# A change to a kernel

A Trainium2 kernel in Tile for eight cores. Each change is traced through the code before it is run; then its result is given, and at the end why.

## The inputs

From the reference program:

~~~python
kernel_name = 'mk_seq_preln_d1_jaxref_r8_515cb0'
~~~

The reference program's inputs, by name, type and shape, before any split over the cores:

~~~text
L0_attn_x: bfloat16 [8, 512, 256]
L0_attn_Wq: bfloat16 [256, 256]
L0_attn_bq: bfloat16 [256]
L0_attn_Wk: bfloat16 [64, 256]
L0_attn_bk: bfloat16 [64]
L0_attn_Wv: bfloat16 [64, 256]
L0_attn_bv: bfloat16 [64]
L0_attn_Wo: bfloat16 [256, 256]
L0_attn_bo: bfloat16 [256]
L0_ffn_gate_w: bfloat16 [64, 256]
L0_ffn_gu_w: bfloat16 [64, 128, 256]
L0_ffn_dp_w: bfloat16 [64, 256, 64]
L0_ffn_sh_gate_w: bfloat16 [64, 256]
L0_ffn_sh_up_w: bfloat16 [64, 256]
L0_ffn_sh_down_w: bfloat16 [256, 64]
L0_ffn_sh_gate1_w: bfloat16 [1, 256]
~~~

## The kernel

This version passes the check below.

~~~python
import contextlib
import numpy as np
import ml_dtypes
from concourse import mybir
import concourse.bass as bass
from concourse.libnrt import (
    PhysicalAddress,
    get_dma_mask_from_physical,
    logical_to_physical_core_id,
)
BF = mybir.dt.bfloat16
F32 = mybir.dt.float32
ACT = mybir.ActivationFunctionType
ALU = mybir.AluOpType
AX = mybir.AxisListType
ALL = ("core_a", "core_b", "hbm")
GROUPS = [list(range(8))]
T = 512
NEG = -1e30
def input_shard_spec():
    return {
        "L0_attn_x": (ALL, None, None),
        "L0_ffn_gu_w": (ALL, None, None),
        "L0_ffn_dp_w": (ALL, None, None),
    }
def _consts():
    ident = np.eye(128, dtype=np.float32)
    r = np.arange(128)
    perm = ((r[:, None] // 32 == r[None, :] // 32) & (r[:, None] % 16 == r[None, :] % 16)).astype(np.float32)
    src = np.concatenate([np.arange(16), np.arange(8, 16), np.arange(0, 8)])
    selq = np.zeros((128, 4, 2, 32), np.float32)
    selk = np.zeros((128, 4, 32), np.float32)
    for a in range(32):
        for j in range(4):
            selk[16 * j + src[a], j, a] = 1.0
            for g in range(4):
                if j < 2:
                    selq[64 * j + 16 * g + src[a], g, j, a] = 1.0
    fold = perm * (r[None, :] % 32 < 16)
    kone = (r[:, None] % 32 // 4 == 4).astype(np.float32)
    mask_t = np.where(r[None, :] > r[:, None], NEG, 0.0)
    mats = np.concatenate([ident, perm, selq.reshape(128, 256), selk.reshape(128, 128), mask_t, mask_t.T, fold, kone], 1)
    d = np.arange(8, dtype=np.float32)
    theta = (10000.0 ** (-2.0 * d / 16.0)).astype(np.float32)
    ang = np.arange(1, T + 1, dtype=np.float32)[None, :] * theta[:, None]
    cos = np.cos(ang)
    sin = np.sin(ang)
    cs = np.tile(np.concatenate([cos, cos, -sin, sin], 0), (4, 1))
    b = ml_dtypes.bfloat16
    return mats.astype(b), cs.astype(b)
def kernel(tc, ins, outs):
    nc = tc.nc
    out = outs[0]
    mats_np, cs_np = _consts()
    mats_d = nc.inline_tensor(mats_np, name="kmats")
    cs_d = nc.inline_tensor(cs_np, name="kcs")
    with contextlib.ExitStack() as es:
        pool = es.enter_context(tc.tile_pool(name="sb", bufs=1))
        work = es.enter_context(tc.tile_pool(name="wk", bufs=3))
        psum = es.enter_context(tc.tile_pool(name="ps", bufs=1, space=bass.MemoryType.PSUM))
        dram = es.enter_context(tc.tile_pool(name="dr", bufs=1, space=bass.MemoryType.DRAM))
        ET = mybir.EngineType
        es.enter_context(tc.manual_schedule(engines={ET.PE, ET.Activation, ET.DVE, ET.Pool}))
        def ps_tile(tag, shape, dt=F32):
            return psum.tile(shape, dt, tag=tag, name=tag, bufs={"gu": 3, "S": 3, "av": 1, "acc": 1}[tag])
        x = pool.tile([128, 4, 256], BF, name="x")
        xs = ins["L0_attn_x"].rearrange("o (c p) h -> p (o c) h", p=128)
        mats = pool.tile([128, 1025], BF, name="mats")
        wq_n = pool.tile([128, 2, 256], BF, name="wq_n")
        wkv_n = pool.tile([64, 2, 256], BF, name="wkv_n")
        b_n = pool.tile([128, 3], BF, name="b_n")
        cs = pool.tile([128, T], BF, name="cs")
        gu_n = pool.tile([128, 8, 256], BF, name="gu_n")
        dp_n = pool.tile([128, 2, 8, 64], BF, name="dp_n")
        wo_n = pool.tile([128, 2, 256], BF, name="wo_n")
        gt_n = pool.tile([65, 256], BF, name="gt_n")
        sh_n = pool.tile([128, 256], BF, name="sh_n")
        sd_n = pool.tile([128, 2, 64], BF, name="sd_n")
        bvb = pool.tile([128, 64], BF, name="bvb")
        bob = pool.tile([128, 256], BF, name="bob")
        gus = ins["L0_ffn_gu_w"].rearrange("e i h -> i e h")
        nc.sync.dma_start(out=x[:], in_=xs)
        nc.scalar.dma_start(out=wq_n[:], in_=ins["L0_attn_Wq"].rearrange("(c p) h -> p c h", p=128))
        nc.sync.dma_start(out=mats[:], in_=mats_d[:, :])
        nc.sync.dma_start(out=gu_n[:, 0:4], in_=gus[:, 0:4])
        nc.sync.dma_start(out=gu_n[:, 4:8], in_=gus[:, 4:8])
        nc.scalar.dma_start(out=wkv_n[:, 0], in_=ins["L0_attn_Wk"][:, :])
        nc.scalar.dma_start(out=wkv_n[:, 1], in_=ins["L0_attn_Wv"][:, :])
        for ht in range(2):
            nc.sync.dma_start(
                out=dp_n[:, ht], in_=ins["L0_ffn_dp_w"][:, 128 * ht : 128 * ht + 128].rearrange("e p i -> p e i")
            )
        nc.scalar.dma_start(out=cs[:], in_=cs_d[:, :])
        nc.gpsimd.dma_start(out=b_n[:, 0:2], in_=ins["L0_attn_bq"].rearrange("(c p) -> p c", p=128))
        nc.gpsimd.dma_start(out=b_n[0:64, 2:3], in_=ins["L0_attn_bk"][:].unsqueeze(1))
        nc.gpsimd.dma_start(out=bvb[:], in_=ins["L0_attn_bv"][:].partition_broadcast(128))
        nc.sync.dma_start(out=wo_n[:], in_=ins["L0_attn_Wo"].rearrange("(c p) h -> p c h", p=128))
        nc.sync.dma_start(out=bob[:], in_=ins["L0_attn_bo"][:].partition_broadcast(128))
        nc.sync.dma_start(out=gt_n[0:64], in_=ins["L0_ffn_gate_w"][:, :])
        nc.sync.dma_start(out=gt_n[64:65], in_=ins["L0_ffn_sh_gate1_w"][:, :])
        nc.sync.dma_start(out=sh_n[0:64], in_=ins["L0_ffn_sh_gate_w"][:, :])
        nc.sync.dma_start(out=sh_n[64:128], in_=ins["L0_ffn_sh_up_w"][:, :])
        nc.sync.dma_start(out=sd_n[:], in_=ins["L0_ffn_sh_down_w"].rearrange("(two p) i -> p two i", two=2))
        land = pool.tile([128, 8, 4, 256], BF, name="land")
        nc.vector.memset(land[:].rearrange("p a b c -> p (a b c)"), 0.0)
        mhalf = pool.tile([128, 1], F32, name="mhalf")
        nc.gpsimd.memset(mhalf[:], -0.5)
        va = pool.tile([128, 4, 4, 17], BF, name="va")
        nc.gpsimd.memset(va[:, :, :, 16:17], 1.0)
        ident = mats[:, 0:128]
        perm = mats[:, 128:256]
        selq = mats[:, 256:512]
        selk = mats[0:64, 512:640]
        late_q = mats[:, 640:768]
        late_k = mats[:, 768:896]
        fold = mats[:, 896:1024]
        kone = pool.tile([128, 1], F32, name="kone")
        mps = [pool.tile([128, 532], BF, name=f"mp{i}") for i in range(2)]
        for t in mps:
            nc.gpsimd.memset(t[:], 0.0)
        def transpose(dst_ps, src, k):
            nc.tensor.transpose(dst_ps, src, ident[0:k, 0:k])
        wg_m = [pool.tile([128, 1024], BF, name=f"wg_m{i}") for i in range(2)]
        wd_m = pool.tile([128, 1024], BF, name="wd_m")
        wg = [pool.tile([128, 8, 1024], BF, name=f"wg{i}") for i in range(2)]
        wd = pool.tile([128, 8, 1024], BF, name="wd")
        cc = es.enter_context(
            tc.collective(replica_groups=GROUPS, shared_outs=[wg[0][:], wg[1][:], wd[:], land[:]], sems=7)
        )
        def bcast(k, dst, src):
            inc = cc.remote_dma_broadcast_einops(dst[:], src[:], remote_sem=cc.sems[k], repeat="R p f -> S p R f")
            cc.wait_inc(cc.sems[k], inc, acquire=[dst[:]])
        def prep_gu(half):
            ps = ps_tile("gu", [128, 2, 2, 2, 2, 64], BF)
            for prl in range(2):
                for kt in range(2):
                    for e2 in range(2):
                        transpose(ps[:, prl, kt, :, e2, :], gu_n[:, 4 * half + 2 * prl + e2, kt * 128 : kt * 128 + 128], 128)
            pf = ps[:].rearrange("p a b c d e -> p (a b c d e)")
            nc.scalar.copy(wg_m[half][:, 0:512], pf[:, 0:512])
            nc.vector.tensor_copy(wg_m[half][:, 512:1024], pf[:, 512:1024])
            bcast(half, wg[half], wg_m[half])
        def prep_dp():
            ps = ps_tile("gu", [128, 4, 2, 128], BF)
            for pr in range(4):
                for tw in range(2):
                    transpose(ps[:, pr, tw], dp_n[:, tw, 2 * pr : 2 * pr + 2].rearrange("p a b -> p (a b)"), 128)
            pf = ps[:].rearrange("p a b c -> p (a b c)")
            nc.scalar.copy(wd_m[:, 0:512], pf[:, 0:512])
            nc.vector.tensor_copy(wd_m[:, 512:1024], pf[:, 512:1024])
            bcast(2, wd, wd_m)
        xb = pool.tile([128, 4, 256], F32, name="xb")
        xhT = pool.tile([128, 2, T], BF, name="xhT")
        xh1 = pool.tile([128, 4, 256], BF, name="xh1")
        mv1 = pool.tile([128, 4, 2], F32, name="mv1")
        rs1 = pool.tile([128, 4], F32, name="rs1")
        def ln1_stats():
            for i in range(4):
                st = work.tile([128, 6], F32, name="st")
                nc.vector.bn_stats(st[:], x[:, i])
                nc.vector.bn_aggr(mv1[:, i], st[:])
            ve = work.tile([128, 4], F32, name="ve1", bufs=1)
            nc.vector.tensor_scalar(ve[:], mv1[:, :, 1], 1e-5, None, ALU.add)
            nc.gpsimd.tensor_tensor(rs1[:], ve[:], mhalf[:].to_broadcast([128, 4]), ALU.pow)
        def ln1(i):
            nc.vector.tensor_scalar(xh1[:, i], x[:, i], mv1[:, i, 0:1], rs1[:, i : i + 1], ALU.subtract, ALU.mult)
            ps = ps_tile("S", [128, 2, 128], BF)
            for kt in range(2):
                transpose(ps[:, kt], xh1[:, i, kt * 128 : (kt + 1) * 128], 128)
            nc.scalar.copy(xhT[:, :, i * 128 : (i + 1) * 128], ps[:])
        wqT = pool.tile([128, 2, 4, 128], BF, name="wqT")
        wkvT = pool.tile([128, 2, 192], BF, name="wkvT")
        bqk = pool.tile([128, 5], F32, name="bqk")
        def prep_qkv():
            nc.vector.tensor_copy(kone[:], mats[:, 1024:1025])
            for kt in range(2):
                ps = ps_tile("S", [128, 4, 2, 64])
                for ot in range(2):
                    nc.tensor.matmul(
                        ps[:, :, ot], wq_n[:, ot, kt * 128 : kt * 128 + 128], selq, start=True, stop=True,
                        skip_group_check=True,
                    )
                wf = wqT[:, kt].rearrange("p a b -> p (a b)")
                pf = ps[:].rearrange("p a b c -> p (a b c)")
                if kt == 0:
                    nc.scalar.copy(wf, pf)
                else:
                    nc.vector.tensor_copy(wf, pf)
            ps = ps_tile("av", [128, 2, 192])
            for kt in range(2):
                sl = slice(kt * 128, kt * 128 + 128)
                nc.tensor.matmul(ps[:, kt, 0:128], wkv_n[:, 0, sl], selk, start=True, stop=True, skip_group_check=True)
                nc.tensor.matmul(
                    ps[:, kt, 128:192], wkv_n[:, 1, sl], ident[0:64, 0:64], start=True, stop=True, skip_group_check=True
                )
            nc.scalar.copy(wkvT[:], ps[:])
            ps = ps_tile("acc", [128, 5])
            for g in range(4):
                for ot in range(2):
                    nc.tensor.matmul(
                        ps[64 * ot : 64 * ot + 64, g : g + 1], selq[:, 64 * g : 64 * g + 64], b_n[:, ot : ot + 1],
                        start=True, stop=True, skip_group_check=True,
                    )
            nc.tensor.matmul(ps[:, 4:5], selk, b_n[0:64, 2:3], start=True, stop=True, skip_group_check=True)
            nc.vector.tensor_copy(bqk[:], ps[:])
        qT = pool.tile([128, 4, T], BF, name="qT")
        kT = pool.tile([128, T], BF, name="kT")
        kaug = pool.tile([128, T], BF, name="kaug")
        def qkv(t0, t1):
            n = t1 - t0
            sl = slice(t0, t1)
            ps = ps_tile("S", [128, n])
            for kt in range(2):
                nc.tensor.matmul(ps[:], wkvT[:, kt, 0:128], xhT[:, kt, sl], start=kt == 0, stop=kt == 1)
            k32 = work.tile([128, 384], BF, name="k32")
            nc.vector.scalar_tensor_tensor(k32[:, 0:n], ps[:], bqk[:, 4:5], cs[:, sl], ALU.add, ALU.mult)
            yield
            for g in range(4):
                pq = ps_tile("gu", [128, n])
                for kt in range(2):
                    nc.tensor.matmul(pq[:], wqT[:, kt, g], xhT[:, kt, sl], start=kt == 0, stop=kt == 1)
                nc.vector.scalar_tensor_tensor(qT[:, g, sl], pq[:], bqk[:, g : g + 1], cs[:, sl], ALU.add, ALU.mult)
                yield
            ps2 = ps_tile("S", [128, n])
            nc.tensor.matmul(ps2[:], perm, k32[:, 0:n], start=True, stop=True)
            nc.scalar.copy(kT[:, sl], ps2[:])
            ps2 = ps_tile("S", [128, n])
            nc.tensor.matmul(ps2[:], fold, k32[:, 0:n], start=True, stop=True)
            nc.scalar.activation(kaug[:, sl], ps2[:], ACT.Identity, bias=kone[:])
            for i in range(t0 // 128, t1 // 128):
                pv = ps_tile("S", [128, 64])
                for kt in range(2):
                    nc.tensor.matmul(
                        pv[:], xhT[:, kt, i * 128 : (i + 1) * 128], wkvT[:, kt, 128:192], start=kt == 0, stop=kt == 1
                    )
                nc.vector.tensor_tensor(
                    va[:, i, :, 0:16],
                    pv[:].rearrange("p (j d) -> p j d", j=4),
                    bvb[:].rearrange("p (j d) -> p j d", j=4),
                    ALU.add,
                )
                yield
        wsm = pool.tile([128, 2, 450], BF, name="wsm")
        sdT = pool.tile([64, 256], BF, name="sdT")
        def prep_small():
            ps = ps_tile("acc", [128, 2, 450], BF)
            for kt in range(2):
                sl = slice(kt * 128, (kt + 1) * 128)
                for ot in range(2):
                    transpose(ps[:, kt, ot * 128 : (ot + 1) * 128], wo_n[:, ot, sl], 128)
                transpose(ps[:, kt, 256:384], sh_n[:, sl], 128)
                transpose(ps[:, kt, 384:449], gt_n[:, sl], 65)
            nc.scalar.copy(wsm[:, :, 0:449], ps[:, :, 0:449])
            ps = ps_tile("S", [64, 2, 128], BF)
            for tw in range(2):
                transpose(ps[:, tw], sd_n[:, tw], 128)
            nc.vector.tensor_copy(sdT[:], ps[:].rearrange("p a b -> p (a b)"))
        woT = wsm[:, :, 0:256]
        shT = wsm[:, :, 256:384]
        gtT = wsm[:, :, 384:449]
        avs = {}
        def attention(i):
            q_sl = slice(i * 128, (i + 1) * 128)
            L = (i + 1) * 128
            nh = (4, 2, 1, 1)[i]
            mx = work.tile([128, 16], F32, name="mx", bufs=2)
            order = [(g, j) for g in range(0, 4, nh) for j in range(4)]
            for b0 in range(0, len(order), 3):
                batch = [(g, j, ps_tile("S", [128, nh, L])) for g, j in order[b0 : b0 + 3]]
                for h in range(nh):
                    for g, j, S in batch:
                        rows = slice(32 * j, 32 * j + 32)
                        nc.tensor.matmul(
                            S[:, h], qT[rows, g + h, q_sl], kT[rows, 0:L], start=h == 0, stop=False,
                            skip_group_check=True,
                        )
                for g, j, S in batch:
                    nc.tensor.matmul(
                        S[:, :, i * 128 : L], late_k, ident.unsqueeze(1).to_broadcast([128, nh, 128]),
                        start=False, stop=True, skip_group_check=True,
                    )
                    nc.vector.tensor_reduce(mx[:, 4 * j + g : 4 * j + g + nh], S[:], AX.X, ALU.max)
                yield
            mp = mps[i % 2]
            nc.vector.tensor_scalar(
                mp[:, 16:532].rearrange("p (g r) -> p g r", r=129)[:, :, 0:128:32],
                mx[:].rearrange("p (j g) -> p g j", g=4), -1.0, None, ALU.mult,
            )
            pm = ps_tile("S", [128, 4, 128])
            nc.tensor.matmul(pm[:], fold, qT[:, :, q_sl], start=True, stop=False, skip_group_check=True)
            for g in range(4):
                nc.tensor.matmul(
                    pm[:, g], mp[:, g * 128 : (g + 1) * 128], ident, start=False, stop=g == 3, skip_group_check=True
                )
            qaug = work.tile([128, 4, 128], BF, name="qaug", bufs=2)
            nc.scalar.copy(qaug[:], pm[:])
            yield
            av = ps_tile("av", [128, 16, 17])
            avs[i] = av
            PT = work.tile([128, 4, 4, 4, 128], BF, name="PT", bufs=2)
            def weigh(kt, j):
                for g in range(4):
                    nc.tensor.matmul(
                        av[:, 4 * j + g], PT[:, kt, j, g], va[:, kt, j],
                        start=(kt == i and j == 0 and g == 0), stop=(kt == 0), skip_group_check=True,
                    )
            prev = []
            units = [(kt, j) for kt in range(i, -1, -1) for j in range(4)]
            for b0 in range(0, len(units), 3):
                batch = [(kt, j, ps_tile("S", [128, 4, 128])) for kt, j in units[b0 : b0 + 3]]
                for kt, j, S in batch:
                    rows = slice(32 * j, 32 * j + 32)
                    nc.tensor.matmul(
                        S[:], kaug[rows, kt * 128 : (kt + 1) * 128], qaug[rows], start=True, stop=kt != i,
                        skip_group_check=True,
                    )
                for kt, j, S in batch:
                    if kt == i:
                        nc.tensor.matmul(
                            S[:], late_q, ident.unsqueeze(1).to_broadcast([128, 4, 128]),
                            start=False, stop=True, skip_group_check=True,
                        )
                    nc.scalar.activation(PT[:, kt, j], S[:], ACT.Exp, scale=0.25)
                for p in prev:
                    weigh(*p)
                prev = units[b0 : b0 + 3]
                yield
            for p in prev:
                weigh(*p)
        x1 = pool.tile([128, 4, 256], F32, name="x1")
        x2T = pool.tile([128, 2, T], BF, name="x2T")
        wTd = dram.tile([4, 66, 128], BF, name="wTd")
        wb = {}
        def post(i, wscale):
            av = avs[i]
            rl = work.tile([128, 16], F32, name="rl")
            nc.vector.reciprocal(rl[:], av[:, :, 16])
            y = work.tile([128, 16, 16], BF, name="y")
            nc.vector.tensor_tensor(y[:], av[:, :, 0:16], rl[:].unsqueeze(2).to_broadcast([128, 16, 16]), ALU.mult)
            pt = ps_tile("S", [128, 2, 128], BF)
            yf = y[:].rearrange("p a b -> p (a b)")
            for c in range(2):
                transpose(pt[:, c], yf[:, c * 128 : (c + 1) * 128], 128)
            yT = work.tile([128, 2, 128], BF, name="yT")
            nc.scalar.copy(yT[:], pt[:])
            yield
            po = ps_tile("S", [128, 256])
            for c in range(2):
                nc.tensor.matmul(po[:], yT[:, c], woT[:, c], start=c == 0, stop=c == 1)
            nc.vector.tensor_tensor(x1[:, i], po[:], xb[:, i], ALU.add)
            xh = work.tile([128, 256], BF, name="xh")
            st = work.tile([128, 6], F32, name="st")
            nc.vector.bn_stats(st[:], x1[:, i])
            mv = work.tile([128, 2], F32, name="mv")
            nc.vector.bn_aggr(mv[:], st[:])
            ve = work.tile([128, 1], F32, name="ve")
            nc.vector.tensor_scalar(ve[:], mv[:, 1:2], 1e-5, None, ALU.add)
            rs = work.tile([128, 1], F32, name="rs")
            nc.gpsimd.tensor_tensor(rs[:], ve[:], mhalf[:], ALU.pow)
            yield
            nc.vector.tensor_scalar(xh[:], x1[:, i], mv[:, 0:1], rs[:], ALU.subtract, ALU.mult)
            yield
            pt = ps_tile("S", [128, 2, 128], BF)
            for c in range(2):
                transpose(pt[:, c], xh[:, c * 128 : (c + 1) * 128], 128)
            nc.scalar.copy(x2T[:, :, i * 128 : (i + 1) * 128], pt[:])
            yield
            pl = ps_tile("S", [128, 65])
            for c in range(2):
                nc.tensor.matmul(pl[:], x2T[:, c, i * 128 : (i + 1) * 128], gtT[:, c], start=c == 0, stop=c == 1)
            lg = work.tile([128, 65], F32, name="lg")
            nc.vector.tensor_copy(lg[:], pl[:])
            yield
            m8 = work.tile([128, 8], F32, name="m8")
            nc.vector.max(m8[:], lg[:, 0:64])
            nb = work.tile([128, 1], F32, name="nb1")
            nc.vector.tensor_scalar(nb[:], m8[:, 0:1], -1.0, None, ALU.mult)
            ex = work.tile([128, 64], F32, name="ex")
            nc.scalar.activation(ex[:], lg[:, 0:64], ACT.Exp, bias=nb[:], scale=1.0)
            sg = work.tile([128, 1], F32, name="sg")
            nc.scalar.activation(sg[:], lg[:, 64:65], ACT.Exp, scale=-1.0)
            yield
            mr = work.tile([128, 64], F32, name="mr")
            nc.vector.match_replace(mr[:], m8[:], lg[:, 0:64], 3e38)
            sel = work.tile([128, 64], F32, name="sel")
            sm = work.tile([128, 2], F32, name="sm")
            nc.vector.scalar_tensor_tensor(sel[:], mr[:], 3e38, ex[:], ALU.is_ge, ALU.mult, accum_out=sm[:, 0:1])
            nc.vector.tensor_scalar(sm[:, 1:2], sg[:], 1.0, None, ALU.add)
            rsm = work.tile([128, 2], F32, name="rsm")
            nc.vector.reciprocal(rsm[:], sm[:])
            w = work.tile([128, 65], BF, name="w")
            nc.vector.tensor_scalar(
                w[:, 0:64].rearrange("p (e2 pr) -> p pr e2", e2=2),
                sel[:].rearrange("p (pr e2) -> p pr e2", e2=2),
                rsm[:, 0:1], wscale, ALU.mult, ALU.mult,
            )
            nc.vector.tensor_scalar(w[:, 64:65], rsm[:, 1:2], wscale, None, ALU.mult)
            yield
            pw = ps_tile("S", [65, 128], BF)
            nc.tensor.transpose(pw[:], w[:], ident)
            wT = work.tile([65, 128], BF, name="wT")
            nc.scalar.copy(wT[:], pw[:])
            nc.sync.dma_start(out=wTd[i, 0:65], in_=wT[:])
            wbi = work.tile([128, 32, 128], BF, name="wb", bufs=2)
            wbs = work.tile([64, 128], BF, name="wbs", bufs=2)
            wb[i] = (wbi, wbs)
            for e2 in range(2):
                nc.sync.dma_start(
                    out=wbi[64 * e2 : 64 * e2 + 64].rearrange("p a b -> p (a b)"),
                    in_=wTd[i, 32 * e2 : 32 * e2 + 32].rearrange("a b -> (a b)").partition_broadcast(64),
                )
            nc.sync.dma_start(out=wbs[:], in_=wTd[i, 64].partition_broadcast(64))
        res = pool.tile([128, 4, 256], BF, name="res")
        def experts(i, tanh):
            sl = slice(i * 128, (i + 1) * 128)
            wbi, wbs = wb[i]
            acc = ps_tile("acc", [128, 256])
            groups = [(8, 0)] + [(rp, h) for h in range(2) for rp in range(4)]
            pend = []
            def down(gi, t3):
                rp, h = groups[gi]
                P, n = (64, 1) if rp == 8 else (128, 4)
                for q in range(n):
                    if rp == 8:
                        rw = sdT[:]
                    else:
                        r, pr = 2 * rp + q // 2, 2 * h + q % 2
                        rw = wd[:, r, 256 * pr : 256 * pr + 256]
                    nc.tensor.matmul(
                        acc[:], t3[0:P, q], rw, start=(gi == 0 and q == 0), stop=(gi == 8 and q == n - 1),
                        skip_group_check=True,
                    )
            for gi, (rp, h) in enumerate(groups):
                shared = rp == 8
                P, n = (64, 1) if shared else (128, 4)
                bank = []
                for ty in range(2):
                    ps = ps_tile("gu", [128, 4, 128])
                    bank.append(ps)
                    for q in range(n):
                        for kt in range(2):
                            if shared:
                                lw = shT[:, kt, ty * 64 : ty * 64 + 64]
                            else:
                                r, prl = 2 * rp + q // 2, q % 2
                                o = ((prl * 2 + kt) * 2 + ty) * 128
                                lw = wg[h][:, r, o : o + 128]
                            nc.tensor.matmul(
                                ps[0:P, q], lw, x2T[:, kt, sl], start=kt == 0, stop=kt == 1, skip_group_check=True
                            )
                gp, up = bank[0][0:P, 0:n], bank[1][0:P, 0:n]
                if shared:
                    wt = wbs[:].unsqueeze(1)
                    view = lambda t: t[0:P, 0:n]
                else:
                    wt = wbi[:].rearrange("p (r h q) t -> p r h q t", r=8, h=2)[:, 2 * rp : 2 * rp + 2, h]
                    view = lambda t: t[:].rearrange("p (a b) t -> p a b t", a=2)
                t2 = work.tile([128, 4, 128], BF, name="t2", bufs=6)
                t3 = work.tile([128, 4, 128], BF, name="t3", bufs=4)
                s = work.tile([128, 4, 128], BF, name="s", bufs=4)
                if tanh:
                    th = work.tile([128, 4, 128], BF, name="th", bufs=3)
                    nc.scalar.activation(th[0:P, 0:n], gp, ACT.Tanh, scale=0.5)
                    nc.vector.scalar_tensor_tensor(s[0:P, 0:n], th[0:P, 0:n], 1.0, gp, ALU.add, ALU.mult)
                    if True:
                        u = work.tile([128, 4, 128], BF, name="u", bufs=3)
                        nc.scalar.copy(u[0:P, 0:n], up)
                        nc.vector.tensor_tensor(t2[0:P, 0:n], s[0:P, 0:n], u[0:P, 0:n], ALU.mult)
                    nc.gpsimd.tensor_tensor(view(t3), view(t2), wt, ALU.mult)
                else:
                    nc.scalar.activation(s[0:P, 0:n], gp, ACT.Silu)
                    nc.vector.tensor_tensor(t2[0:P, 0:n], s[0:P, 0:n], up, ALU.mult)
                    nc.vector.tensor_tensor(view(t3), view(t2), wt, ALU.mult)
                pend.append((gi, t3))
                if len(pend) > 2:
                    down(*pend.pop(0))
                yield
            for p in pend:
                down(*p)
            nc.vector.tensor_tensor(res[:, i], acc[:], x1[:, i], ALU.add)
        ov = out.rearrange("b (c p) h -> p b c h", p=128)
        def send(i):
            recv = cc.sems[3 + i]
            for arm in tc.SwitchCoreId([mybir.EngineType.Pool], n=128):
                lg = arm.logical
                base, me = lg - lg % 8, lg % 8
                root = logical_to_physical_core_id(base, arm.node_id_4, trn_type="TRN2")
                pa = PhysicalAddress.from_phys(root, node_id=arm.node_id_4)
                if me != 0:
                    cc.remote_dma(
                        land[:, me, i], res[:, i], remote_sem=recv, pid=pa.pnc, routing_id=pa.rid,
                        dma_engine_mask=get_dma_mask_from_physical(arm.pa.phys, root),
                    )
                else:
                    tot = 0
                    for r in range(1, 8):
                        ph = logical_to_physical_core_id(base + r, arm.node_id_4, trn_type="TRN2")
                        tot += bin(get_dma_mask_from_physical(ph, root)).count("1")
                    cc.wait_inc(recv, tot, acquire=[land[:, :, i]])
            nc.sync.dma_start(out=ov[:, 0, i], in_=res[:, i])
            nc.sync.dma_start(out=ov[:, 1:8, i], in_=land[:, 1:8, i])
        def run(*gens):
            for _ in mix(*gens):
                pass
        def seq(*gens):
            for g in gens:
                yield from g
        def mix(main, other=(), per=1.0):
            other = iter(other)
            due = 0.0
            for _ in main:
                due += per
                while due >= 1.0:
                    due -= 1.0
                    next(other, None)
                yield
        def drain(g):
            for _ in g:
                pass
        def step(g, n):
            for _ in range(n):
                next(g, None)
        def seq(*gens):
            for g in gens:
                yield from g
        def mix(main, other, per):
            due = 0.0
            for _ in main:
                due += per
                while due >= 1.0:
                    due -= 1.0
                    next(other, None)
                yield
        def each(*fns):
            for f in fns:
                r = f()
                if r is not None:
                    yield from r
                else:
                    yield
        def add_bo():
            for i in range(4):
                nc.gpsimd.tensor_tensor(xb[:, i], x[:, i], bob[:], ALU.add)
        ln1_stats()
        ln1(0)
        prep_qkv()
        drain(qkv(0, 128))
        fill = each(
            lambda: prep_gu(0), prep_small, add_bo, lambda: ln1(1), lambda: ln1(2), lambda: ln1(3), lambda: prep_gu(1),
            lambda: prep_dp(), lambda: qkv(128, 512),
        )
        drain(mix(attention(0), fill, 1))
        rest = seq(fill, attention(1), post(1, 0.5), attention(2), post(2, 0.5), attention(3), post(3, 1.0))
        drain(mix(post(0, 0.5), rest, 2))
        e0, e1, e2, e3 = (experts(i, i < 3) for i in range(4))
        step(e0, 2)
        drain(mix(e0, rest, 2.2))
        drain(mix(e1, rest, 2.2))
        drain(mix(e2, rest, 2.5))
        drain(rest)
        step(e3, 3)
        for i in range(3):
            send(i)
        drain(e3)
        send(3)
~~~

## The check

Each version is built for the chip and then run in the instruction-level simulator with its race detector on. The run must end, and the outputs must be finite and agree with the reference within bounds. A version can fail by a data race, a semaphore race, a deadlock, NaN or inf, wrong values, a read of memory that it has not written, or a refusal by the build. The simulator fills memory that was never written with NaN and refuses most reads of bytes that still belong to an earlier tile. Tile gives a tile its slot at its first write; tiles of one tag take their slots in the order in which the code first writes them, while other ready work may be reordered; a deadlock over slots is found when the kernel is built.

## Change 1, to the kernel above

~~~diff
--- before.py
+++ after.py
@@ -17,6 +17,8 @@
 GROUPS = [list(range(8))]
 T = 512
 NEG = -1e30
+HEADROOM = 75.0
+L_MIN = 1e-26
 def input_shard_spec():
     return {
         "L0_attn_x": (ALL, None, None),
@@ -37,7 +39,11 @@
                 if j < 2:
                     selq[64 * j + 16 * g + src[a], g, j, a] = 1.0
     fold = perm * (r[None, :] % 32 < 16)
-    kone = (r[:, None] % 32 // 4 == 4).astype(np.float32)
+    aug = (r[:, None] % 32 - 16 == np.arange(4)[None, :]).astype(np.float32)
+    kone = -aug.sum(1, keepdims=True)
+    first = (r[:, None] // 32 == r[None, :] // 32) & (r[:, None] % 32 < 16)
+    seln = np.stack([first * aug[None, :, g] for g in range(4)], 1)
+    mats2 = np.concatenate([seln.reshape(128, 512), seln.sum(1) * 1.046875, aug], 1)
     mask_t = np.where(r[None, :] > r[:, None], NEG, 0.0)
     mats = np.concatenate([ident, perm, selq.reshape(128, 256), selk.reshape(128, 128), mask_t, mask_t.T, fold, kone], 1)
     d = np.arange(8, dtype=np.float32)
@@ -47,12 +53,13 @@
     sin = np.sin(ang)
     cs = np.tile(np.concatenate([cos, cos, -sin, sin], 0), (4, 1))
     b = ml_dtypes.bfloat16
-    return mats.astype(b), cs.astype(b)
+    return mats.astype(b), mats2.astype(b), cs.astype(b)
 def kernel(tc, ins, outs):
     nc = tc.nc
     out = outs[0]
-    mats_np, cs_np = _consts()
+    mats_np, mats2_np, cs_np = _consts()
     mats_d = nc.inline_tensor(mats_np, name="kmats")
+    mats2_d = nc.inline_tensor(mats2_np, name="kmats2")
     cs_d = nc.inline_tensor(cs_np, name="kcs")
     with contextlib.ExitStack() as es:
         pool = es.enter_context(tc.tile_pool(name="sb", bufs=1))
@@ -66,6 +73,7 @@
         x = pool.tile([128, 4, 256], BF, name="x")
         xs = ins["L0_attn_x"].rearrange("o (c p) h -> p (o c) h", p=128)
         mats = pool.tile([128, 1025], BF, name="mats")
+        mats2 = pool.tile([128, 644], BF, name="mats2")
         wq_n = pool.tile([128, 2, 256], BF, name="wq_n")
         wkv_n = pool.tile([64, 2, 256], BF, name="wkv_n")
         b_n = pool.tile([128, 3], BF, name="b_n")
@@ -91,6 +99,7 @@
                 out=dp_n[:, ht], in_=ins["L0_ffn_dp_w"][:, 128 * ht : 128 * ht + 128].rearrange("e p i -> p e i")
             )
         nc.scalar.dma_start(out=cs[:], in_=cs_d[:, :])
+        nc.scalar.dma_start(out=mats2[:], in_=mats2_d[:, :])
         nc.gpsimd.dma_start(out=b_n[:, 0:2], in_=ins["L0_attn_bq"].rearrange("(c p) -> p c", p=128))
         nc.gpsimd.dma_start(out=b_n[0:64, 2:3], in_=ins["L0_attn_bk"][:].unsqueeze(1))
         nc.gpsimd.dma_start(out=bvb[:], in_=ins["L0_attn_bv"][:].partition_broadcast(128))
@@ -114,6 +123,11 @@
         late_q = mats[:, 640:768]
         late_k = mats[:, 768:896]
         fold = mats[:, 896:1024]
+        seln = mats2[:, 0:512]
+        selkn = mats2[:, 512:640]
+        augc = pool.tile([128, 4], F32, name="augc")
+        half = pool.tile([128, 1], F32, name="half")
+        nc.gpsimd.memset(half[:], 0.5)
         kone = pool.tile([128, 1], F32, name="kone")
         mps = [pool.tile([128, 532], BF, name=f"mp{i}") for i in range(2)]
         for t in mps:
@@ -173,6 +187,7 @@
         bqk = pool.tile([128, 5], F32, name="bqk")
         def prep_qkv():
             nc.vector.tensor_copy(kone[:], mats[:, 1024:1025])
+            nc.vector.tensor_copy(augc[:], mats2[:, 640:644])
             for kt in range(2):
                 ps = ps_tile("S", [128, 4, 2, 64])
                 for ot in range(2):
@@ -206,27 +221,38 @@
         qT = pool.tile([128, 4, T], BF, name="qT")
         kT = pool.tile([128, T], BF, name="kT")
         kaug = pool.tile([128, T], BF, name="kaug")
-        def qkv(t0, t1):
+        k32 = pool.tile([128, T], BF, name="k32")
+        ksq = pool.tile([128, T], BF, name="ksq")
+        qaug = pool.tile([128, 4, T], BF, name="qaug")
+        def k_copies(t0, t1):
+            sl = slice(t0, t1)
+            ps = ps_tile("S", [128, t1 - t0])
+            nc.tensor.matmul(ps[:], perm, k32[:, sl], start=True, stop=True)
+            nc.scalar.copy(kT[:, sl], ps[:])
+        def qkv(t0, t1, norms):
             n = t1 - t0
             sl = slice(t0, t1)
             ps = ps_tile("S", [128, n])
             for kt in range(2):
                 nc.tensor.matmul(ps[:], wkvT[:, kt, 0:128], xhT[:, kt, sl], start=kt == 0, stop=kt == 1)
-            k32 = work.tile([128, 384], BF, name="k32")
-            nc.vector.scalar_tensor_tensor(k32[:, 0:n], ps[:], bqk[:, 4:5], cs[:, sl], ALU.add, ALU.mult)
-            yield
+            nc.vector.scalar_tensor_tensor(k32[:, sl], ps[:], bqk[:, 4:5], cs[:, sl], ALU.add, ALU.mult)
+            nc.scalar.activation(ksq[:, sl], ps[:], ACT.Square, bias=bqk[:, 4:5])
+            yield
+            sq = work.tile([128, 4, 384], BF, name="sq", bufs=1) if norms else None
             for g in range(4):
                 pq = ps_tile("gu", [128, n])
                 for kt in range(2):
                     nc.tensor.matmul(pq[:], wqT[:, kt, g], xhT[:, kt, sl], start=kt == 0, stop=kt == 1)
                 nc.vector.scalar_tensor_tensor(qT[:, g, sl], pq[:], bqk[:, g : g + 1], cs[:, sl], ALU.add, ALU.mult)
+                if norms:
+                    nc.scalar.activation(sq[:, g, 0:n], pq[:], ACT.Square, bias=bqk[:, g : g + 1])
+                if g == 0:
+                    if not norms:
+                        k_copies(t0, t1)
+                    ps = ps_tile("S", [128, n])
+                    nc.tensor.matmul(ps[:], fold, k32[:, sl], start=True, stop=True)
+                    nc.scalar.activation(kaug[:, sl], ps[:], ACT.Identity, bias=kone[:])
                 yield
-            ps2 = ps_tile("S", [128, n])
-            nc.tensor.matmul(ps2[:], perm, k32[:, 0:n], start=True, stop=True)
-            nc.scalar.copy(kT[:, sl], ps2[:])
-            ps2 = ps_tile("S", [128, n])
-            nc.tensor.matmul(ps2[:], fold, k32[:, 0:n], start=True, stop=True)
-            nc.scalar.activation(kaug[:, sl], ps2[:], ACT.Identity, bias=kone[:])
             for i in range(t0 // 128, t1 // 128):
                 pv = ps_tile("S", [128, 64])
                 for kt in range(2):
@@ -238,6 +264,34 @@
                     pv[:].rearrange("p (j d) -> p j d", j=4),
                     bvb[:].rearrange("p (j d) -> p j d", j=4),
                     ALU.add,
+                )
+            yield
+            if not norms:
+                return
+            nk = ps_tile("S", [128, 4, 128])
+            nc.tensor.matmul(nk[:].rearrange("p a b -> p (a b)"), selkn, ksq[:], start=True, stop=True)
+            km = work.tile([128, 4], F32, name="km", bufs=1)
+            nc.vector.tensor_reduce(km[:], nk[:], AX.X, ALU.max)
+            for i in range(1, 4):
+                nc.vector.tensor_tensor(km[:, i : i + 1], km[:, i : i + 1], km[:, i - 1 : i], ALU.max)
+            nq = ps_tile("S", [128, 3, 128])
+            for g in range(4):
+                nc.tensor.matmul(
+                    nq[:].rearrange("p a b -> p (a b)"), seln[:, 128 * g : 128 * g + 128], sq[:, g], start=g == 0,
+                    stop=g == 3,
+                )
+            b2 = work.tile([128, 3, 128], F32, name="b2", bufs=1)
+            nc.vector.tensor_tensor(b2[:], nq[:], km[:, 1:4].unsqueeze(2).to_broadcast([128, 3, 128]), ALU.mult)
+            bd = work.tile([128, 3, 128], F32, name="bd", bufs=1)
+            nc.gpsimd.tensor_tensor(bd[:], b2[:], half[:].unsqueeze(2).to_broadcast([128, 3, 128]), ALU.pow)
+            yield
+            sh = work.tile([128, 3, 128], BF, name="sh", bufs=1)
+            nc.vector.tensor_scalar(sh[:], bd[:], 4 * HEADROOM, 0.0, ALU.subtract, ALU.max)
+            for g in range(4):
+                pf = ps_tile("S", [128, n])
+                nc.tensor.matmul(pf[:], fold, qT[:, g, sl], start=True, stop=True)
+                nc.vector.scalar_tensor_tensor(
+                    qaug[:, g, sl], sh[:].rearrange("p a b -> p (a b)"), augc[:, g : g + 1], pf[:], ALU.mult, ALU.add
                 )
                 yield
         wsm = pool.tile([128, 2, 450], BF, name="wsm")
@@ -258,8 +312,7 @@
         woT = wsm[:, :, 0:256]
         shT = wsm[:, :, 256:384]
         gtT = wsm[:, :, 384:449]
-        avs = {}
-        def attention(i):
+        def true_max(i):
             q_sl = slice(i * 128, (i + 1) * 128)
             L = (i + 1) * 128
             nh = (4, 2, 1, 1)[i]
@@ -284,7 +337,7 @@
             mp = mps[i % 2]
             nc.vector.tensor_scalar(
                 mp[:, 16:532].rearrange("p (g r) -> p g r", r=129)[:, :, 0:128:32],
-                mx[:].rearrange("p (j g) -> p g j", g=4), -1.0, None, ALU.mult,
+                mx[:].rearrange("p (j g) -> p g j", g=4), 1.0, None, ALU.mult,
             )
             pm = ps_tile("S", [128, 4, 128])
             nc.tensor.matmul(pm[:], fold, qT[:, :, q_sl], start=True, stop=False, skip_group_check=True)
@@ -292,53 +345,57 @@
                 nc.tensor.matmul(
                     pm[:, g], mp[:, g * 128 : (g + 1) * 128], ident, start=False, stop=g == 3, skip_group_check=True
                 )
-            qaug = work.tile([128, 4, 128], BF, name="qaug", bufs=2)
-            nc.scalar.copy(qaug[:], pm[:])
-            yield
+            nc.scalar.copy(qaug[:, :, q_sl], pm[:])
+            yield
+        yall = pool.tile([128, 4, 16, 16], BF, name="yall")
+        lall = pool.tile([128, 4, 16], F32, name="lall")
+        def attention(i):
+            q_sl = slice(i * 128, (i + 1) * 128)
             av = ps_tile("av", [128, 16, 17])
-            avs[i] = av
-            PT = work.tile([128, 4, 4, 4, 128], BF, name="PT", bufs=2)
-            def weigh(kt, j):
+            def weigh(kt, j, P):
                 for g in range(4):
                     nc.tensor.matmul(
-                        av[:, 4 * j + g], PT[:, kt, j, g], va[:, kt, j],
+                        av[:, 4 * j + g], P[:, g], va[:, kt, j],
                         start=(kt == i and j == 0 and g == 0), stop=(kt == 0), skip_group_check=True,
                     )
             prev = []
             units = [(kt, j) for kt in range(i, -1, -1) for j in range(4)]
             for b0 in range(0, len(units), 3):
                 batch = [(kt, j, ps_tile("S", [128, 4, 128])) for kt, j in units[b0 : b0 + 3]]
+                PT = work.tile([128, 3, 4, 128], BF, name="PT", bufs=4)
                 for kt, j, S in batch:
                     rows = slice(32 * j, 32 * j + 32)
                     nc.tensor.matmul(
-                        S[:], kaug[rows, kt * 128 : (kt + 1) * 128], qaug[rows], start=True, stop=kt != i,
+                        S[:], kaug[rows, kt * 128 : (kt + 1) * 128], qaug[rows, :, q_sl], start=True, stop=kt != i,
                         skip_group_check=True,
                     )
-                for kt, j, S in batch:
+                for u, (kt, j, S) in enumerate(batch):
                     if kt == i:
                         nc.tensor.matmul(
                             S[:], late_q, ident.unsqueeze(1).to_broadcast([128, 4, 128]),
                             start=False, stop=True, skip_group_check=True,
                         )
-                    nc.scalar.activation(PT[:, kt, j], S[:], ACT.Exp, scale=0.25)
+                    nc.scalar.activation(PT[:, u], S[:], ACT.Exp, scale=0.25)
                 for p in prev:
                     weigh(*p)
-                prev = units[b0 : b0 + 3]
+                prev = [(kt, j, PT[:, u]) for u, (kt, j, S) in enumerate(batch)]
                 yield
             for p in prev:
                 weigh(*p)
+            nc.vector.tensor_scalar(lall[:, i], av[:, :, 16], 1e-30, None, ALU.max)
+            rl = work.tile([128, 16], F32, name="rl")
+            nc.vector.reciprocal(rl[:], lall[:, i])
+            nc.vector.tensor_tensor(
+                yall[:, i], av[:, :, 0:16], rl[:].unsqueeze(2).to_broadcast([128, 16, 16]), ALU.mult
+            )
+            yield
         x1 = pool.tile([128, 4, 256], F32, name="x1")
         x2T = pool.tile([128, 2, T], BF, name="x2T")
         wTd = dram.tile([4, 66, 128], BF, name="wTd")
         wb = {}
         def post(i, wscale):
-            av = avs[i]
-            rl = work.tile([128, 16], F32, name="rl")
-            nc.vector.reciprocal(rl[:], av[:, :, 16])
-            y = work.tile([128, 16, 16], BF, name="y")
-            nc.vector.tensor_tensor(y[:], av[:, :, 0:16], rl[:].unsqueeze(2).to_broadcast([128, 16, 16]), ALU.mult)
             pt = ps_tile("S", [128, 2, 128], BF)
-            yf = y[:].rearrange("p a b -> p (a b)")
+            yf = yall[:, i].rearrange("p a b -> p (a b)")
             for c in range(2):
                 transpose(pt[:, c], yf[:, c * 128 : (c + 1) * 128], 128)
             yT = work.tile([128, 2, 128], BF, name="yT")
@@ -544,22 +601,40 @@
         ln1_stats()
         ln1(0)
         prep_qkv()
-        drain(qkv(0, 128))
+        drain(qkv(0, 128, False))
         fill = each(
             lambda: prep_gu(0), prep_small, add_bo, lambda: ln1(1), lambda: ln1(2), lambda: ln1(3), lambda: prep_gu(1),
-            lambda: prep_dp(), lambda: qkv(128, 512),
+            lambda: prep_dp(), lambda: qkv(128, 512, True),
         )
-        drain(mix(attention(0), fill, 1))
-        rest = seq(fill, attention(1), post(1, 0.5), attention(2), post(2, 0.5), attention(3), post(3, 1.0))
+        drain(mix(seq(true_max(0), attention(0)), fill, 1.5))
+        rest = seq(fill, attention(1), attention(2), attention(3), post(1, 0.5))
         drain(mix(post(0, 0.5), rest, 2))
-        e0, e1, e2, e3 = (experts(i, i < 3) for i in range(4))
+        e0, e1, e2, e3 = (experts(i, i < 2) for i in range(4))
         step(e0, 2)
-        drain(mix(e0, rest, 2.2))
-        drain(mix(e1, rest, 2.2))
-        drain(mix(e2, rest, 2.5))
+        drain(mix(e0, rest, 3.5))
         drain(rest)
-        step(e3, 3)
-        for i in range(3):
-            send(i)
+        lm = work.tile([128, 1], F32, name="lm", bufs=1)
+        nc.vector.tensor_reduce(lm[:], lall[:, 1:4], AX.XY, ALU.min)
+        bad = work.tile([128, 1], BF, name="bad", bufs=1)
+        nc.vector.tensor_scalar(bad[:], lm[:], L_MIN, None, ALU.is_lt)
+        pb = ps_tile("S", [1, 128], BF)
+        nc.tensor.transpose(pb[:], bad[:], ident)
+        flag = work.tile([1, 1], mybir.dt.int32, name="flag", bufs=1)
+        nc.vector.tensor_reduce(flag[:], pb[:], AX.X, ALU.max)
+        with tc.If(nc.values_load(flag[0:1, 0:1], min_val=0, max_val=1) > 0):
+            k_copies(128, 512)
+            for i in range(1, 4):
+                drain(true_max(i))
+                drain(attention(i))
+            drain(post(1, 0.5))
+        rest = seq(post(2, 1.0), post(3, 1.0))
+        drain(mix(e1, rest, 2))
+        drain(rest)
+        step(e2, 4)
+        send(0)
+        send(1)
+        drain(e2)
+        step(e3, 4)
+        send(2)
         drain(e3)
         send(3)
~~~

### Trace

1. Diff in order.
 - `_consts`: `kone` becomes -1 on rows 16..19 of each 32; new `seln`, `selkn`, `aug` in `mats2` [128, 644], loaded on the scalar queue.
 - New pool tiles `augc`, `half`, `k32`, `ksq`, `qaug`, `yall`, `lall`.
 - `qkv(t0, t1, norms)`: Square on ScalarE, `kT` copy only when `norms` is False, norm bound into `qaug[:, g, 128:512]`; tags "S", "gu"; work tiles `sq`, `km`, `b2`, `bd`, `sh`.
 - `true_max(i)` split from `attention(i)`; `PT` becomes [128, 3, 4, 128] with bufs=4; `av` is normalised inside `attention`.
 - `post` reads `yall`.
 - Tail: `flag` is computed, `tc.If` redoes blocks 1..3 and `post(1, 0.5)`; then e1 with post(2), post(3); e2 uses Silu.

2. Sign of the shift. `kaug` rows 16..19 are `fold` output (0 there) plus -1. `mp` now holds +max at column 16+129g+32j; inside slice g that is 16+g+32j. The matmul with `ident` puts it on row 32j+16+g of `pm`. The product adds -max, so the two sign changes cancel.

3. Norm bound. `seln` slice g sends rows 32j+0..15 of `sq[:, g]` to partition 32j+16+g, which is |q|² of head (j, g). `selkn` gives 1.046875·|k|² there (exact in bf16). Does `nk` over `ksq[:]` (512 columns) read unwritten columns? `nc.scalar.activation(ksq[:, sl], ...)` runs for `norms` False too, so 0:128 comes from the first call and 128:512 from the second. `sq` is [128, 4, 384] and n = 384, full. The running maximum on `km` covers earlier key blocks. Other partitions give 0 ** 0.5 = 0. `sh` times `augc[:, g]` lands on row 16+g only. The exponent is at most 0.25·300 = 75, and e^75 is about 4e32; 512 of them stay below the fp32 limit. The K slack is about 2.3% in the product of norms, above bf16 rounding of `sh`. No inf arises.

4. Operand legality. `nk` is 512 fp32, one bank; `nq` is 384. `b2` has PSUM `nq` and SBUF `km`: one PSUM tensor input. In `scalar_tensor_tensor` for `qaug`, `sh` is SBUF and `pf` PSUM. The Trainium skill's PSUM page bars GpSimd from PSUM; the `pow` works on `b2`, `half` and `bd`, all SBUF. `ps` in `qkv` is read by VectorE and ScalarE, one bank; Tile orders a same-bank pair of engines. `pb` is a bf16 transpose of 128 elements, an even unit-step run.

5. Slots. Each batch takes 3 "S" slots and its readers are emitted before the yield, so interleaved generators find them free. `PT`: one current tile plus one in `prev`, of 4 slots. `av`, bufs=1: attention(i) reads it into `lall` and `yall` before attention(i+1) first writes it. "acc": `prep_small` is fill step 2, long before e0.

6. Order of work. true_max(0) yields 2+1, attention(0) yields 2+1; 6 trips at 1.5 make 9 fill steps: the eight one-step functions and the first step of `qkv(128, 512, True)`. post(0) then has `woT`, `xb`. With 7 yields at 2 it takes 14 steps: the remaining `qkv` steps (4 for g, 1 for v, 1 for the bound, 4 for `qaug`), then attention(1). `qaug` for 128:512 is written before attention(1) reads it. `kT[:, 128:512]` is read only in true_max(1..3), inside the `If` after `k_copies(128, 512)`.

7. Scales. `experts(i, i < 2)`: e2 and e3 use Silu, and post(2), post(3) pass 1.0; e0 and e1 use the tanh form with 0.5. Consistent.

8. The `If`. The condition is `flag > 0`, from `lm < 1e-26`. The inputs go through layer norm before the projections; if |q||k| stays under 300 then `sh` = 0 and l is a sum of exp(score) of ordinary size, so `flag` = 0 is what ordinary inputs give. The fallback is there for rare data. What does code after the `If` need that only the body writes? `qaug`, `yall`, `lall`, `x1`, `x2T` are `pool` tiles created once, and `wTd` is a DRAM tile created once: with the body skipped they keep the earlier results.

9. The body also runs `drain(post(1, 0.5))`. post contains `wbi = work.tile([128, 32, 128], BF, name="wb", bufs=2)`, `wbs = work.tile(...)` and `wb[i] = (wbi, wbs)`. These are Python statements executed while tracing, whatever the runtime branch does. Does e1 take its handle earlier? `wbi, wbs = wb[i]` sits in the body of generator `experts`; e1 is created before but first advanced in `drain(mix(e1, rest, 2))`, after the `If`. So e1 holds the pair made inside the `If`, not the pair from the post(1) in `rest`.

10. Writers of that pair: the three `nc.sync.dma_start` calls into `wbi[64 * e2 : ...]` and `wbs`, all inside the `If`. With `flag` = 0 none executes. Tag "wb" tiles in first-write order: post(0), post(1), post(1) in the `If`, post(2), post(3). With 2 slots the third takes a slot that was post(0)'s or the first post(1)'s. e1 reads `wbs[:].unsqueeze(1)` at gi = 0 (shared group), and `wbi[:]` at gi = 1..8, through Pool `tensor_tensor`. Those bytes still belong to the earlier tile. No `Else` writes them.

11. Could luck save it? If the slot were the first post(1)'s, the bytes would equal the right weights, yet they would still be an earlier tile's bytes, which the check refuses to read. If it were post(0)'s, block 1 would also use block 0's router weights and be wrong.

12. Remaining: wb for post(3) waits for e1's last reads of a slot; its DMAs sit on SP, on which e1 does not depend, so no cycle closes.

13. Forecast: the arithmetic and slots hold; the met-first fault is e1's first read of `wbs`, a tile whose only writes lie in a branch not taken. The refused read comes before any comparison of values; wrong values rank second, and a build that objects to a tile born in the `If` third.

Verdict before the run: it reads memory that it has not written, or goes out of bounds (chance of passing: 12 in 100).

### Result

The version read memory that it had not written, or went out of bounds.

~~~text
concourse.bass_interp.WorkerFailure: Worker process crashed during simulation: 1 (exit code 1), 2 (exit code 1), 3 (exit code 1), 4 (exit code 1), 5 (exit code 1), 6 (exit code 1), 7 (exit code 1), 8 (exit code 1)
Worker 1 raised RuntimeError: Attempt to read data for sbuf tensor wbs_1732 (id: 209) accessed memory that's potentially conflicting with
- wbs_606 (line 462, id: 92)
(The other workers' errors are in this exception's `raised`, and on stderr.)
~~~

## Trying a fix

Steps 9 and 10 found this fault: `wbs_1732` (id 209) is the tile that `post(1, 0.5)` creates inside the untaken `tc.If`. The message's line 462 and id 92 belong to `wbs_606`, the earlier tile still owning those bytes. The repeated `post(1, 0.5)` must refill the first pair.

~~~diff
--- before.py
+++ after.py
@@ -459,7 +459,9 @@
             nc.scalar.copy(wT[:], pw[:])
             nc.sync.dma_start(out=wTd[i, 0:65], in_=wT[:])
-            wbi = work.tile([128, 32, 128], BF, name="wb", bufs=2)
-            wbs = work.tile([64, 128], BF, name="wbs", bufs=2)
-            wb[i] = (wbi, wbs)
+            if i not in wb:
+                wbi = work.tile([128, 32, 128], BF, name="wb", bufs=2)
+                wbs = work.tile([64, 128], BF, name="wbs", bufs=2)
+                wb[i] = (wbi, wbs)
+            wbi, wbs = wb[i]
             for e2 in range(2):
                 nc.sync.dma_start(
~~~

The first `post(1, 0.5)` fills the pair unconditionally, and a taken branch overwrites the same tiles, so `e1` reads valid weights either way. Four pairs now pass through two slots: `post(2)` follows `post(0)`, while `post(3)` waits for the last reads of `e1`, which needs none of its DMAs. The remaining risk is a fault in `e1` to `e3` or the sends that the stopped run hid, or a value outside bounds. Chance of passing: 85 in 100.

The patched version passed the check.

The pass confirms that one pair for block 1, filled before the `tc.If`, removes the refused read. The patch cures the fault and gives up nothing of the change, since `post(1, 0.5)` still refills that pair in the branch. The refused read shows that the branch was skipped in that run, and the pass does not show a taken one; the patched version was not run on a chip.

## Why change 1 failed

The deciding rule is that a Python rebinding takes effect while the kernel is traced, whereas a write inside `tc.If` takes effect only when the branch is taken. The check's text gives the other half: most reads of bytes that still belong to an earlier tile are refused, and this one was. Before the change each block's `post` ran once, outside any branch, so every pair was filled.

On a chip, if the slot is post(0)'s, block 1 would be weighted with block 0's router values, by the code; not run.

The trace in hindsight. The forecast before the run was right, and steps 9 and 10 decided it. Step 8 is slightly false in "if |q||k| stays under 300 then `sh` = 0": `selkn` carries the factor 1.046875, so `bd` is about 1.023 times the product of norms and `sh` = 0 needs a product of at most about 293; the fault does not turn on it. Step 11's open choice of slot is narrowed by the message to one earlier tile, likely post(0)'s. Step 8's "`flag` = 0 is what ordinary inputs give" was an expectation about the data; the refused read fits a skipped branch. Wrong values, ranked second, did not appear after the fault was mended: the patched version passed.

To carry over. When a runtime `If` re-runs a helper that allocates pool tiles and stores their handles in a Python dict, check which handle the code after the `If` picks up and whether that tile is written when the branch is skipped.
